# A change to a kernel

A Trainium2 kernel in raw Bass. Each change is traced through the code before it is run; then its result is given, and at the end why.

## The inputs

From the reference program:

~~~python
kernel_name = 'mk_gnn_resnorm_d2_gnn_r8_7d9b43'
_drawn_inputs = setup_inputs
def setup_inputs(seed: int=0):
    np.random.seed(seed)
    _w = jnp.asarray
    def _rec_inputs():
        import jax
        import jax.numpy as jnp
        _gk = jax.random.key(seed)
        x = 0.0001712 + 1 * jax.random.normal(jax.random.fold_in(_gk, 1), (12500, 16), jnp.float32)
        src = jax.random.randint(jax.random.fold_in(_gk, 2), (400000,), 0, 12500, jnp.int32)
        dst = jax.random.randint(jax.random.fold_in(_gk, 3), (400000,), 0, 12500, jnp.int32)
        _o = jnp.argsort(dst, stable=True)
        src = src[_o]
        dst = dst[_o]
        return (x, src, dst)
    x, src, dst = _rec_inputs()
    def _L0_gnn_setup():
        import jax, jax.numpy as jnp
        import numpy as np
        STALK_DIM = 16
        N_NODES = 6250
        N_EDGES = 50000
        HIDDEN = 64
        key = jax.random.key(seed)
        k1, k2, k3, k4 = jax.random.split(key, 4)
        d = STALK_DIM
        x = jax.random.normal(k1, (N_NODES, d), dtype=jnp.float32)
        edge_index = jax.random.randint(k2, (2, N_EDGES), 0, N_NODES, dtype=jnp.int64)
        W1 = jax.random.normal(k3, (HIDDEN, 2 * d), dtype=jnp.float32) * (1.0 / np.sqrt(2 * d))
        b1 = jnp.zeros((HIDDEN,), dtype=jnp.float32)
        W2 = jax.random.normal(k4, (d, HIDDEN), dtype=jnp.float32) * (1.0 / np.sqrt(HIDDEN))
        b2 = jnp.zeros((d,), dtype=jnp.float32)
        return {'x': x, 'edge_index': edge_index, 'W1': W1, 'b1': b1, 'W2': W2, 'b2': b2}
    _L0_gnn_all = _L0_gnn_setup()
    _L0_gnn_in = {k: v for k, v in _L0_gnn_all.items() if k in ('W1', 'b1', 'W2', 'b2')}
    del _L0_gnn_all
    def _L1_gnn_setup():
        import jax, jax.numpy as jnp
        import numpy as np
        key = jax.random.key(seed)
        k1, k2, k3, k4 = jax.random.split(key, 4)
        N, E, D = (12500, 400000, 16)
        x = jax.random.normal(k1, (N, D), dtype=jnp.float32)
        edge_index = jax.random.randint(k2, (2, E), 0, N, dtype=jnp.int64)
        s = 1.0 / np.sqrt(D)
        W1 = jax.random.normal(k3, (D, 16), dtype=jnp.float32) * s
        b1 = jnp.zeros((16,), dtype=jnp.float32)
        W2 = jax.random.normal(k4, (16, 16), dtype=jnp.float32) * s
        b2 = jnp.zeros((16,), dtype=jnp.float32)
        return {'x': x, 'edge_index': edge_index, 'W1': W1, 'b1': b1, 'W2': W2, 'b2': b2}
    _L1_gnn_all = _L1_gnn_setup()
    _L1_gnn_in = {k: v for k, v in _L1_gnn_all.items() if k in ('W1', 'b1', 'W2', 'b2')}
    del _L1_gnn_all
    return {'x': x, 'src': src, 'dst': dst, 'L0_gnn_W1': _L0_gnn_in['W1'], 'L0_gnn_b1': _L0_gnn_in['b1'], 'L0_gnn_W2': _L0_gnn_in['W2'], 'L0_gnn_b2': _L0_gnn_in['b2'], 'L1_gnn_W1': _L1_gnn_in['W1'], 'L1_gnn_b1': _L1_gnn_in['b1'], 'L1_gnn_W2': _L1_gnn_in['W2'], 'L1_gnn_b2': _L1_gnn_in['b2']}
def setup_inputs(seed=0):
    import zlib
    import numpy as np
    out = dict(_drawn_inputs(seed))
    spreads = {'L0_gnn_b1': (0.0, 0.8),
     'L0_gnn_b2': (0.0, 0.53),
     'L1_gnn_b1': (0.0, 0.1),
     'L1_gnn_b2': (0.0, 0.1)}
    factors = {}
    for name, (base, spread) in spreads.items():
        noise = np.random.default_rng([zlib.crc32(name.encode()), seed]).standard_normal(out[name].shape)
        drawn = base * np.exp(spread * noise) if base else spread * noise
        out[name] = jnp.asarray(drawn.astype(out[name].dtype))
    for name, factor in factors.items():
        out[name] = (out[name] * factor).astype(out[name].dtype)
    return out
~~~

## The kernel

This version passes the check below. Parts that the changes do not touch are left out, as marked.

~~~python
import math
import numpy as np
import concourse.bass as bass
import concourse.mybir as mybir
from contextlib import ExitStack
def ceil_div(a, b):
    return -(-a // b)
def gnn_kernel(nc, x, src, dst, mlp_w1, mlp_b1, mlp_w2, mlp_b2, gcn_w1, gcn_b1, gcn_w2, gcn_b2, out):
    F32, I32, BF16, U8 = mybir.dt.float32, mybir.dt.int32, mybir.dt.bfloat16, mybir.dt.uint8
    ALU, ACT, AX = mybir.AluOpType, mybir.ActivationFunctionType, mybir.AxisListType
    P = 128
    N, D = x.shape
# ... lines 13 to 16 left out
    NW = NB // 2
# ... lines 18 to 22 left out
    BANK = 512
# ... lines 24 to 26 left out
    CH = 8
    CPR = WID // CH
# ... lines 29 to 31 left out
    NST = 488
    assert NST * P >= (E + (CH - 1) * ROWS) // CH + ROWS * (NW - 1) + (P - 1) * NW
    LW = 512
    NONE = LW * P
    ZERO = NST * P
    FAR = 1 << 20
    BAD = (1 << 22) - 1
    G = NST // 2
# ... lines 40 to 44 left out
    HALF = NB // 2
# ... lines 46 to 53 left out
    XW = 3 * D
    RW = 3 * D + 2
    ctx = ExitStack()
    with ctx:
        ctx.enter_context(nc.allow_non_contiguous_dma(reason="small transposed weights"))
        def sb(name, shape, dt=F32, of=None):
            return (of or ctx).enter_context(nc.sbuf_tensor(name, shape, dt))
        def sem(name):
            return ctx.enter_context(nc.semaphore(name))
        def dram(name, shape, dt=F32):
            return nc.dram_tensor(name, shape, dt, kind="Internal").ap()
        dst_samples = dram("dst_samples", [P, BLOCKS])
        dst_blocks = dram("dst_blocks", [P * BLOCKS, BLOCK])
        key_rows = dram("key_rows", [EP, P])
        chunk_keys = dram("chunk_keys", [P * CPR, CH])
        dst_wide = dram("dst_wide", [P, WID], BF16)
        xd_rows = dram("xd_rows", [P * CPR, CH * XW])
        src_list = dram("src_list", [NONE, 1])
        dst_list = dram("dst_list", [NONE, 1])
# ... lines 73 to 79 stand in the diff
        before = sb("before", [P, P])
        first = sb("first", [P, P])
# ... lines 82 to 98 left out
        src_idx = sb("src_idx", [P, LW], I32)
        dst_idx = sb("dst_idx", [P, LW], I32)
# ... lines 101 to 141 left out
        pb = ExitStack()
# ... lines 143 to 165 left out
        seg_idx = sb("seg_idx", [P, COLS], I32, of=pb)
# ... lines 167 to 170 left out
        tots = sb("tots", [P, 2, NW], of=pb)
        sts_i = sb("sts_i", [P, 2, NW], I32, of=pb)
        sts = sb("sts", [P, 2, NW + 1], of=pb)
        sts_end = sb("sts_end", [P, 2, NW + 1], of=pb)
        lead = sb("lead", [P, 2, NW + 1], of=pb)
        cums = sb("cums", [P, NW], of=pb)
        shift = sb("shift", [P, 1], of=pb)
        at_src = sb("at_src", [P, NW], of=pb)
# ... lines 179 to 185 stand in the diff
        pad_c = sb("pad_c", [P, 1], of=pb)
        put_pad = sb("put_pad", [P, 1], I32, of=pb)
        val_pad = sb("val_pad", [P, 1], of=pb)
        lists = sb("lists", [P, 2, LW], of=pb)
        list_keep = sb("list_keep", [P, 2, LW], of=pb)
# ... lines 191 to 222 left out
        xs_buf = [sb(f"xs_buf{k}", [P, 2, CH, XW], of=pe_) for k in range(4)]
# ... lines 224 to 234 left out
        whole = [sb(f"whole{k}", [P, 2 * CH, 2, D], of=pe_) for k in range(2)]
# ... lines 236 to 240 left out
        msg_out = [sb(f"msg_out{k}", [P, 2, 2 * CH, RW], BF16, of=pe_) for k in range(2)]
        rel_st = [sb(f"rel_st{k}", [P, 2 * CH, 2], BF16, of=pe_) for k in range(2)]
        pe_.close()
        pf = ExitStack()
        ctx.enter_context(pf)
        got = [sb(f"got{k}", [P, 2, CH * RW], BF16, of=pf) for k in range(4)]
        lane_hot2 = [sb(f"lane_hotb{k}", [P, 2 * CH, 2 * P], BF16, of=pf) for k in range(2)]
        rel_neg2 = sb("rel_negb", [P, FAR_TILES2], of=pf)
        apart2 = sb("apartb", [P, FAR_TILES2, 2 * P], BF16, of=pf)
# ... lines 250 to 256 stand in the diff
        agg = sb("agg", [P, NB, D], of=pf)
        tmp = sb("tmp", [P, NB, D], of=pf)
        node_xt = sb("node_xt", [P, NG * P], of=pf)
        pf.close()
        ps = ctx.enter_context(nc.psum_tensor("ps", [P, 8 * BANK], F32))
# ... lines 262 to 282 left out
        ps_val = [ps[:, k * BANK:k * BANK + CH * 3 * D].rearrange("p (t c) -> p t c", c=3 * D) for k in range(4)]
# ... lines 284 to 301 left out
        list_zeroed, lists_cleared, none_cleared = sem("list_zeroed"), sem("lists_cleared"), sem("none_cleared")
# ... lines 303 to 319 left out
        xd_got = [sem(f"xd_got{k}") for k in range(4)]
# ... lines 321 to 326 left out
        lhot_ready, msgs_ready, group_done = sem("lhot_ready"), sem("msgs_ready"), sem("group_done")
        msgs_cleared, rest_ready, rel_copied, pieces_copied = sem("msgs_cleared"), sem("rest_ready"), sem("rel_copied"), sem("pieces_copied")
        pacc_ready, acc_added = sem("pacc_ready"), sem("acc_added")
        msg_stored = [sem(f"msg_stored{k}") for k in range(2)]
        got_rows = [sem(f"got_rows{k}") for k in range(4)]
        lhot2_ready = [sem(f"lhot2_ready{l}") for l in range(3)]
        pacc2_ready = [sem(f"pacc2_ready{l}") for l in range(3)]
# ... lines 334 to 338 left out
        val_copied = [sem(f"val_copied{l}") for l in range(2)]
        val_stored = [[sem(f"val_stored{l}_{k}") for k in range(2)] for l in range(2)]
        parts_ready = [sem(f"parts_ready{l}") for l in range(3)]
        nt_in, nt_ready, nt_copied, nh_ready = sem("nt_in"), sem("nt_ready"), sem("nt_copied"), sem("nh_ready")
        key_copied = sem("key_copied")
        xs_used = sem("xs_used")
# ... lines 345 to 357 left out
        flat = "a b -> (a b)"
        key_v = key_rows.rearrange(flat).rearrange("(p t) -> p t", p=P)
        dst_wide_v = dst_wide.rearrange(flat)
# ... lines 361 to 367 stand in the diff
        N_WEIGHTS = 3 * 4 + 2 + 2 + 2 + 2 + 2 * PER
        MARKS = 2 * NW + 1
        LAST = G // 4 - 1
        p3_done = sem("p3_done")
# ... lines 372 to 374 left out
        def _(sp):
# ... lines 376 to 383 left out
            sp.wait_ge(keys_ready, 1)
            sp.dma_start(key_v, key_f[:, :]).then_inc(keys_stored, 16)
# ... lines 386 to 394 stand in the diff
            sp.dma_start(dst_wide, dst_perm[:, :, :].rearrange("p j e -> p (j e)")).then_inc(sorted_stored, 16)
            sp.wait_ge(marks_put, 16 * MARKS)
            for l, of in enumerate((src_list, dst_list)):
# ... lines 398 to 400 left out
            def load_wide(row, e):
                sp.dma_start(dw_in[e][:, :], dst_wide_v[bass.ds(row * WID, WID)].partition_broadcast(P)).then_inc(dw_got[e], 16)
            def store_row(i, e):
                sp.wait_ge(rowx_copied, i * 2 + (e + 1))
                sp.dma_start(xd_v[:, bass.ds(i * 2 + e, 1), :],
# ... lines 406 to 408 left out
            with sp.Fori(0, P // 2 - 1) as i:
# ... lines 410 to 417 left out
            sp.wait_ge(turn_copied, 2)
            sp.dma_start(turn8_v, turned_8[:, :, :]).then_inc(wide_stored, 16)
# ... lines 420 to 459 stand in the diff
            sp.wait_ge(out_stored, 32)
        @block.gpsimd
        def _(pool):
# ... lines 463 to 486 left out
            def gather(into, table, index):
                return pool.indirect_dma_start(out=into, out_offset=None, in_=table,
                                               in_offset=bass.IndirectOffsetOnAxis(index, 0))
            pool.wait_ge(blocks_stored, 32)
            for s in range(PROBES):
                pool.wait_ge(probe_ready, s + 1)
                for h in range(HALF):
                    at = s % 2 * HALF + h
                    gather(found[:, h, :], dst_samples if s < 2 else dst_blocks, probe_i[:, at:at + 1]).then_inc(found_got, 16)
# ... lines 496 to 499 left out
            for c in range(COLS):
                gather(keys[0][:, c * P:(c + 1) * P], key_rows, seg_idx[:, c:c + 1]).then_inc(seg_got, 16)
            def mark(into, at, value):
                pool.indirect_dma_start(out=into, out_offset=bass.IndirectOffsetOnAxis(at, 0), in_=value, in_offset=None,
                                        bounds_check=NONE - 1, oob_is_err=False).then_inc(marks_put, 16)
            pool.wait_ge(lists_cleared, 32)
# ... lines 506 to 512 stand in the diff
            for s in range(NST):
                if s % 4 == 0:
                    pool.wait_ge(rowx_copied, 2 + s // 4)
                gather(src_key[:, s * CH:(s + 1) * CH], chunk_keys, src_idx[:, s:s + 1]).then_inc(keys_got, 16)
# ... lines 517 to 546 stand in the diff
            w1_t = mlp_w1.rearrange("o f -> f o")
            w2_t = mlp_w2.rearrange("o f -> f o")
# ... lines 549 to 570 left out
            with act.Fori(0, GROUPS // 2) as i:
# ... lines 572 to 574 left out
            def root(n):
                act.wait_ge(sqrt_in, n)
# ... lines 577 to 582 stand in the diff
                at = act.value_load(row_at[0:1, bass.ds(row, 1)], min_val=0, max_val=NW * 12 * D)
                act.activation(row_tab[e][:, :], parts[:, bass.ds(at, 12 * D)], ACT.Copy).then_inc(rtab_ready, 1)
            def copy_row(i, e, more=True, warm=True):
# ... lines 586 to 588 left out
                if warm:
                    act.wait_ge(xd_stored[e], i * 16)
                for c in range(0, COLS, 16):
                    d = min(c + 16, COLS)
                    last = act.activation(xd_out[e][:, c:d, 0:2 * D], ps_row[e][:, c:d, :], ACT.Copy)
# ... lines 594 to 613 left out
            def tables(i, q):
                for h in range(2):
                    at = act.value_load(wide_at[0:1, 0, bass.ds(i * 8 + (2 * q + h), 1)], min_val=0, max_val=NW * 12 * D)
                    last = act.activation(wide_tab[q % 2][:, h, :], parts[:, bass.ds(at, 12 * D)], ACT.Copy)
                last.then_inc(wtab_ready, 1)
            def put_x(i, q):
                s = q % 4
                act.wait_ge(px_ready, i * 4 + (q + 1))
                act.wait_ge(xd_got[s], i * 32 + (32 * (q // 4) + 32))
# ... lines 623 to 625 left out
                act.activation(pair[:, :, :, D:2 * D], xs_buf[s][:, :, :, 0:D], ACT.Copy).then_inc(x_ready, 1)
            def copy_rel(i, q):
# ... lines 628 to 630 left out
                act.activation(rel_st[q % 2][:, :, :], rel.unsqueeze(2).to_broadcast([P, 2 * CH, 2]), ACT.Copy).then_inc(rel_copied, 1)
            def far_hots(i, q):
                act.activation(rel_neg[:, :], src_rel[:, bass.ds(i * (8 * CH) + (2 * CH * q + NEAR), FAR_TILES)], ACT.Copy,
# ... lines 634 to 645 left out
            def copy_pieces(i, q):
                s = q % 2
# ... lines 648 to 654 stand in the diff
                for c, of in enumerate((whole[s], low[s])):
                    last = act.activation(msg_out[s][:, :, :, c * D:(c + 1) * D].rearrange("p s t c -> p t s c"), top_half(of), ACT.Copy)
                last.then_inc(pieces_copied, 1)
            def turn(i, q, ahead=2):
# ... lines 659 to 661 left out
                act.activation(xt[:, :], ps_t, ACT.Copy).then_inc(xt_copied, 1)
# ... lines 663 to 671 left out
                for h in range(2):
                    at = slice(h * 2 * P, (h + 1) * 2 * P)
# ... lines 674 to 680 left out
                if later(i, q, 2):
                    act.wait_ge(xs_used, i * 4 + (q - 1))
# ... lines 683 to 699 left out
            far_hots(LAST, 3)
            for q in (2, 3):
                copy_pieces(LAST, q)
            def far_hots2(l, i, q):
                act.activation(rel_neg2[:, :], dst_key[:, bass.ds(i * (8 * CH) + (2 * CH * q + NEAR2), FAR_TILES2), 0], ACT.Copy,
                               scale=-1.0).then_inc(neg2_ready, 1)
                act.wait_ge(neg2_ready, i * 4 + (l * G + q + 1))
                if l > 0 or later(i, q, 1):
                    act.wait_ge(far2_ready, i * 4 + (l * G + q))
# ... lines 709 to 711 left out
                act.wait_ge(apart2_ready, i * 4 + (l * G + q + 1))
                if later(i, q, 2):
                    act.wait_ge(pacc2_ready[l], i * 8 + (2 * q - 2))
# ... lines 715 to 721 stand in the diff
                               ACT.Copy).then_inc(key_copied, 1)
            act.wait_ge(pacc_ready, G)
            for q in range(4):
                copy_keys(0, q)
                act.wait_ge(key_copied, q + 1)
                far_hots2(0, 0, q)
            with act.Fori(1, G // 4) as i:
                for q in range(4):
                    copy_keys(i, q)
                    act.wait_ge(key_copied, i * 4 + (q + 1))
                    far_hots2(0, i, q)
            root(3)
            for l in range(2):
                act.wait_ge(nt_ready, l + 1)
                for c in range(0, NG * P, BANK):
                    e = min(c + BANK, NG * P)
                    last = act.activation(node_xt[:, c:e], ps_nt[:, c:e], ACT.Copy)
                last.then_inc(nt_copied, 1)
                act.wait_ge(parts_ready[l + 1], 1)
                def tables2(i, q):
                    for h in range(2):
                        at = act.value_load(wide_at[0:1, 1, bass.ds(i * 8 + (2 * q + h), 1)], min_val=0, max_val=NW * 6 * D)
                        last = act.activation(wide_tab2[q % 2][:, h, :], parts[:, bass.ds(at, 6 * D)], ACT.Copy)
                    last.then_inc(wtab2_ready[l], 1)
                def copy_vals(i, q, ahead=True, warm=True):
                    for h in range(2):
                        act.wait_ge(pval_ready[l], i * 8 + (2 * q + h + 1))
# ... lines 749 to 756 stand in the diff
                    copy_vals(0, q, warm=q >= 2)
                with act.Fori(1, LAST) as i:
                    for q in range(4):
                        copy_vals(i, q)
                for q in range(4):
                    copy_vals(LAST, q, ahead=q < 2)
                for q in range(4):
                    far_hots2(l + 1, 0, q)
                with act.Fori(1, G // 4) as i:
# ... lines 766 to 771 left out
        def _(pe):
# ... lines 773 to 822 left out
            def expand_row(i, e, warm=True):
# ... lines 824 to 827 left out
                for t in range(COLS):
                    for half in range(2):
                        for part in range(3):
                            at = (half * 3 + part) * 2 * D
# ... lines 832 to 848 left out
            def expand(i, q):
# ... lines 850 to 852 left out
                for h in range(2):
                    for t in range(CH):
                        for half in range(2):
                            for part in range(3):
                                at = (half * 3 + part) * 2 * D
# ... lines 858 to 861 left out
            def collect(i, q):
                s = q % 2
                pe.wait_ge(msgs_ready, i * 4 + (q + 1))
                pe.wait_ge(pieces_copied, i * 4 + (q + 1))
# ... lines 866 to 876 left out
            def turn(i, q, ahead=True):
# ... lines 878 to 886 left out
                for c in range(4):
                    rows = slice(c * 2 * D, (c + 1) * 2 * D)
# ... lines 889 to 897 left out
                for h in range(2):
                    pe.wait_ge(hid_ready, i * 8 + (2 * q + h + 1))
                    for t in range(CH):
                        at = (2 * h + t // 4) * P
                        last = mm(ps_v[:, h * CH + t, :], hid[:, t % 4, at:at + P], w2c[:, :], start=False, stop=h == 1 and t == CH - 1)
# ... lines 903 to 906 left out
            with pe.Fori(1, LAST) as i:
                for q in range(4):
                    turn(i, q)
            for q in range(4):
                turn(LAST, q, ahead=q < 3)
            for q in range(1, 4):
                collect(LAST, q)
# ... lines 914 to 920 stand in the diff
                        if warm:
# ... lines 922 to 928 stand in the diff
                        last.then_inc(pacc2_ready[l], 1)
                for q in range(4):
                    add_group(0, q, warm=q >= 2)
                with pe.Fori(1, G // 4) as i:
# ... lines 933 to 935 left out
            for l in (1, 2):
# ... lines 937 to 946 left out
                def expand_vals(i, q, warm=True):
# ... lines 948 to 950 left out
                    for h in range(2):
                        if warm:
                            pe.wait_ge(val_copied[l - 1], i * 8 + (2 * q + h - 3))
# ... lines 954 to 966 left out
        def _(dve):
# ... lines 968 to 970 left out
            def step(ins):
                done[0] += 1
                ins.then_inc(dve_done, 1)
                dve.wait_ge(dve_done, base[0] + done[0])
# ... lines 975 to 1002 left out
            def one_hots(e, col):
# ... lines 1004 to 1008 left out
                v.tensor_tensor(hot_hi[e][:, :, :], hi.to_broadcast([P, NB, T]), iota_lo[:, 0:NB, :], ALU.is_equal).then_inc(hot_ready, 1)
# ... lines 1010 to 1130 left out
            v.memset(list_keep[:, :, :], 0.0).then_inc(list_zeroed, 1)
# ... lines 1132 to 1143 left out
            at = 0
            p = 1
            while p < WID:
# ... lines 1147 to 1155 left out
                for n, k in enumerate(level):
# ... lines 1157 to 1194 left out
                    at = 1 - at
# ... lines 1196 to 1227 left out
            step(v.tensor_copy(sts[:, :, 0:NW], sts_i[:, :, :]))
            for l in range(2):
                last = v.tensor_tensor_scan(sts_end[:, l, 0:NW], ones[:, 0:NW], sts[:, l, 0:NW], 0.0, ALU.mult, ALU.add)
            step(last)
            v.tensor_copy(lead[:, :, NW:NW + 1], sts_end[:, :, NW - 1:NW])
            step(v.tensor_tensor(lead[:, :, 0:NW], sts_end[:, :, 0:NW], sts[:, :, 0:NW], ALU.subtract))
            step(v.tensor_scalar(lead[:, :, :], lead[:, :, :], float(P), None, ALU.mult))
            v.tensor_tensor(at_src[:, :], ps_fore[:, 0:NW], lead[:, 0, 0:NW], ALU.add)
            step(v.tensor_tensor_scan(small[0][:, 0:NW], ones[:, 0:NW], tots[:, 1, :], 0.0, ALU.mult, ALU.add))
            step(v.tensor_tensor(small[0][:, 0:NW], small[0][:, 0:NW], tots[:, 1, :], ALU.subtract))
            step(v.tensor_tensor(small[0][:, 0:NW], lead[:, 1, 0:NW], small[0][:, 0:NW], ALU.subtract))
            step(v.tensor_tensor(small[0][:, 0:NW], small[0][:, 0:NW], row_hot[:, :], ALU.mult))
            step(v.tensor_reduce(shift[:, :], small[0][:, 0:NW], AX.X, ALU.add))
# ... lines 1241 to 1256 stand in the diff
            v.tensor_tensor(put_pad[:, :], pad_c[:, :], small[2][:, 0:1], ALU.add)
            v.memset(val_pad[:, :], float(ZERO + 1)).then_inc(marks_ready, 1)
# ... lines 1259 to 1261 left out
            for c in range(LW // P):
                last = v.tensor_scalar(iota_w[:, c * P:(c + 1) * P], iota_f[:, :], float(c * P), None, ALU.add)
            step(last)
            for l in range(2):
# ... lines 1266 to 1271 stand in the diff
            for l in range(2):
                last = v.tensor_tensor_scan(list_val[:, l, :], list_keep[:, l, :], lists[:, l, :], 0.0, ALU.mult, ALU.add)
# ... lines 1274 to 1284 left out
            for l in range(2):
                last = v.tensor_tensor_scan(list_val[:, l, :], list_keep[:, l, :], lists[:, l, :], carry_c[:, l:l + 1], ALU.mult, ALU.add)
# ... lines 1287 to 1289 left out
            v.tensor_scalar(wide_at[0:1, 0, :], ps_wide[0][0:1, :], float(12 * D), None, ALU.mult)
            v.tensor_scalar(wide_at[0:1, 1, :], ps_wide[0][0:1, :], float(6 * D), None, ALU.mult)
            step(v.tensor_scalar(wide_at[0:1, 2, :], ps_wide[1][0:1, :], float(6 * D), None, ALU.mult))
            dve.wait_ge(vals_turned, 1)
            for l, (to, top) in enumerate(((src_idx, P * CPR - 1), (dst_idx, ZERO + P - 1))):
                last = v.tensor_scalar(to[:, :].rearrange("p (r c) -> p c r", c=LW // P),
                                       ps_list[l].rearrange("p (c r) -> p c r", r=P), -1.0, float(top), ALU.add, ALU.min)
# ... lines 1297 to 1303 stand in the diff
            v.memset(xd_out[1][:, :, :], 0.0).then_inc(xd_cleared, 1)
            def row_hots(i, e, warm=True):
                dve.wait_ge(dw_got[e], i * 16 + 16)
                if warm:
                    dve.wait_ge(rowx_ready, i * 2 + (e - 1))
                for half in range(2):
                    last = v.tensor_scalar(dst_hot[e][:, half, :], dw_in[e][:, :], slot_id[:, half:half + 1], None, ALU.is_equal)
                last.then_inc(dhot_ready, 1)
            for e in range(2):
                row_hots(0, e, warm=False)
            with dve.Fori(1, P // 2) as i:
# ... lines 1315 to 1320 left out
            dve.wait_ge(keys_got, 16 * NST)
# ... lines 1322 to 1329 left out
            v.tensor_tensor(src_rel[:, 0:n].rearrange("p (s c) -> p s c", c=CH), half_i[:, :].rearrange("p (s c) -> p s c", c=CH),
                            wide_base[:, 0:NST].unsqueeze(2).to_broadcast([P, NST, CH]), ALU.subtract).then_inc(rel_ready, 1)
# ... lines 1332 to 1352 left out
            def acc_at(i, q, h, kind):
                return dve.value_load(wide_at[0:1, kind, bass.ds(i * 8 + (2 * q + h), 1)], min_val=0, max_val=NW * 6 * D)
# ... lines 1355 to 1360 left out
            def lane_hots(i, q, piece):
                s, at = q % 2, slice(piece * 4, min(piece * 4 + 4, NEAR))
# ... lines 1363 to 1373 left out
            def turn(i, q, ahead=True, begins=True):
# ... lines 1375 to 1388 left out
                if sums:
                    at = [acc_at(i, q - 3, h, 1) for h in range(2)]
# ... lines 1391 to 1398 left out
                if ends:
                    dve.wait_ge(xs_used, i * 4 + q)
# ... lines 1401 to 1430 left out
                if ends:
                    need(b4)
                    if later(i, q, 3):
                        dve.wait_ge(pieces_copied, i * 4 + (q - 2))
                    v.tensor_tensor(whole[p][:, :, :, :], mb, pb_, ALU.subtract).then_inc(group_done, 1)
                    lane_hots(i, q - 1, 1)
                if begins:
                    need(a7)
                    v.tensor_tensor(mirr[s][:, :, ::-1, :], xw, pa_, ALU.subtract).then_inc(xs_used, 1)
                if ends:
                    dve.wait_ge(group_done, i * 4 + q)
                    v.tensor_tensor(low[p][:, :, :, :], whole[p][:, :, :, :], top_half(whole[p]), ALU.subtract).then_inc(rest_ready, 1)
# ... lines 1443 to 1449 stand in the diff
                last = v.memset(msg_out[k][:, :, :, :], 0.0)
            last.then_inc(msgs_cleared, 1)
# ... lines 1452 to 1459 left out
            with dve.Fori(1, LAST) as i:
# ... lines 1461 to 1464 left out
            base[0], done[0] = 0, begun + (LAST - 1) * LINKS * 4
            for q in range(4):
                turn(LAST, q, ahead=q < 2)
            turn(LAST, 4, ahead=False, begins=False)
            for q in range(2, 4):
                dve.wait_ge(pacc_ready, LAST * 4 + (q + 1))
                for h in range(2):
# ... lines 1472 to 1481 stand in the diff
                    if l == 0:
                        dve.wait_ge(key_copied, i * 4 + (q + 1))
                    if warm > 1:
                        dve.wait_ge(pacc2_ready[l], i * 8 + (2 * q - 2))
                    cuts = [0, 5, 9, NEAR2]
                    if warm > 0:
                        at = [acc_at(i, q - 1, h, 2) for h in range(2)]
                    for k in range(3):
                        t = slice(cuts[k], cuts[k + 1])
                        last = lanes(lane_hot2[s][:, t, :], rel[:, t, :], t.stop - t.start)
                        if k < 2 and warm > 0:
                            dve.wait_ge(pacc2_ready[l], i * 8 + (2 * q + k - 1))
                            add_at(i, q - 1, k, at[k], ps_sum[(q - 1) % 2 * 2 + k], acc2_added[l])
                    last.then_inc(lhot2_ready[l], 1)
                for q in range(4):
                    turn(0, q, warm=q)
                with dve.Fori(1, G // 4) as i:
                    for q in range(4):
                        turn(i, q)
                for h in range(2):
                    dve.wait_ge(pacc2_ready[l], LAST * 8 + (7 + h))
                    add_sums(LAST, 3, h, ps_sum[2 + h], acc2_added[l], 2)
                dve.wait_ge(acc2_added[l], 2 * G)
# ... lines 1505 to 1518 left out
            step(v.tensor_reduce(agg[:, :, :], acc_v, AX.X, ALU.add))
            step(v.tensor_tensor(agg[:, :, :], agg[:, :, :], per_node(dis), ALU.mult))
# ... lines 1521 to 1526 stand in the diff
            for l in (1, 2):
                step(v.memset(acc[:, :], 0.0))
# ... lines 1529 to 1532 left out
                def expand_hots(i, q, warm=True):
                    dve.wait_ge(sw2_got[l - 1][q], i * 16 + 16)
                    if warm:
                        dve.wait_ge(pval_ready[l - 1], i * 8 + (2 * q - 2))
                    for half in range(2):
                        last = v.tensor_scalar(wide_hot2[q % 2][:, half, :], sw_in2[q][:, :], slot_id[:, half:half + 1], None, ALU.is_equal)
# ... lines 1539 to 1544 left out
                dve.wait_ge(pval_ready[l - 1], 2 * G)
                dve.wait_ge(val_copied[l - 1], 2 * G)
# ... lines 1547 to 1574 left out
~~~

## The check

Each version is built for the chip and then run in the instruction-level simulator with its race detector on. The run must end, and the outputs must be finite and agree with the reference within bounds. A version can fail by a data race, a semaphore race, a deadlock, NaN or inf, wrong values, a read of memory that it has not written, or a refusal by the build. The simulator fills memory that was never written with NaN and refuses most reads of bytes that still belong to an earlier tile.

## Change 1, to the kernel above

~~~diff
--- before.py
+++ after.py
@@ -73,7 +73,6 @@
         src_wide = dram("src_wide", [LW, CH * P], BF16)
         src_byte = dram("src_byte", [LW, CH * P], U8)
         msg_rows = dram("msg_rows", [ZERO + P, CH * RW], BF16)
-        val_rows = dram("val_rows", [ZERO + P, CH * 3 * D], BF16)
         ident = sb("ident", [P, P])
         ident_b = sb("ident_b", [P, P], BF16)
         ones = sb("ones", [P, P])
@@ -179,7 +178,6 @@
         at_dst = sb("at_dst", [P, NW], of=pb)
         none_at = sb("none_at", [P, NW], of=pb)
         put_src = sb("put_src", [P, NW], I32, of=pb)
-        put_dst = sb("put_dst", [P, NW], I32, of=pb)
         val_src = sb("val_src", [P, NW], of=pb)
         val_dst = sb("val_dst", [P, NW], of=pb)
         pad_f = sb("pad_f", [P, NW + 1], of=pb)
@@ -250,7 +248,7 @@
         sw_in2 = [sb(f"sw_inb{k}", [P, 2 * CH * P], U8, of=pf) for k in range(4)]
         wide_hot2 = [sb(f"wide_hotb{k}", [P, 2, 2 * CH * P], BF16, of=pf) for k in range(2)]
         wide_tab2 = [sb(f"wide_tabb{k}", [P, 2, 6 * D], BF16, of=pf) for k in range(2)]
-        val_out = [sb(f"val_out{k}", [P, 2, CH, 3 * D], BF16, of=pf) for k in range(2)]
+        val_out = [sb(f"val_out{k}", [P, 2, CH, RW], BF16, of=pf) for k in range(2)]
         node_h = sb("node_h", [P, NBP, D], of=pf)
         node_t = sb("node_t", [P, NB, D], of=pf)
         rest_t = sb("rest_t", [P, NB, D], of=pf)
@@ -361,7 +359,6 @@
         src_wide_v = src_wide.rearrange(flat)
         xd_v = xd_rows.rearrange(flat).rearrange("(s e c) -> e s c", e=P, c=COLS * XW)
         msg_v = msg_rows[0:ZERO, :].rearrange("(s p) c -> p s c", p=P)
-        val_v = val_rows[0:ZERO, :].rearrange("(s p) c -> p s c", p=P)
         turn_v = src_wide_v.rearrange("(t k p) -> k t p", k=P, p=P)
         src_byte_v = src_byte.rearrange(flat)
         turn8_v = src_byte_v.rearrange("(t k p) -> k t p", k=P, p=P)
@@ -386,9 +383,6 @@
             sp.wait_ge(list_zeroed, 1)
             for to in (src_list, dst_list):
                 sp.dma_start(to.rearrange("(p c) o -> p (c o)", p=P), list_keep[:, 0, :]).then_inc(lists_cleared, 16)
-            zero_b = list_keep[:, :, :].rearrange("p l c -> p (l c)").bitcast(BF16)
-            sp.dma_start(msg_rows[ZERO:ZERO + P, :], zero_b[:, 0:CH * RW]).then_inc(none_cleared, 16)
-            sp.dma_start(val_rows[ZERO:ZERO + P, :], zero_b[:, 0:CH * 3 * D]).then_inc(none_cleared, 16)
             sp.wait_ge(sorted_ready, 1)
             sp.dma_start(chunk_keys.rearrange("(p c) k -> p (c k)", p=P), sorted_keys[:, :]).then_inc(sorted_stored, 16)
             sp.wait_ge(sorted_ready, 2)
@@ -420,40 +414,41 @@
             sp.wait_ge(wide_stored, 32)
             def load_src(to, got_it, g, of=src_wide_v):
                 sp.dma_start(to[:, :], of[bass.ds(g * (2 * CH * P), 2 * CH * P)].partition_broadcast(P)).then_inc(got_it, 16)
-            def store_msgs(i, q):
-                sp.wait_ge(msgs_ready, i * 4 + (q + 1))
-                sp.wait_ge(pieces_copied, i * 4 + (q + 1))
-                sp.dma_start(msg_v[:, bass.ds(i * 8 + 2 * q, 2), :],
-                             msg_out[q % 2][:, 0, :, :].rearrange("p (s t) c -> p s (t c)", s=2)).then_inc(msg_stored[q % 2], 16)
             for q in range(4):
                 load_src(sw_in[q], sw_got[q], q)
             for q in range(4):
                 sp.wait_ge(whot_ready, q + 1)
                 load_src(sw_in[q], sw_got[q], q + 4)
-            store_msgs(0, 0)
             with sp.Fori(1, LAST) as i:
                 for q in range(4):
                     sp.wait_ge(whot_ready, i * 4 + (q + 1))
                     load_src(sw_in[q], sw_got[q], i * 4 + (q + 4))
-                    store_msgs(i, q - 3)
-            for q in range(-3, 4):
-                store_msgs(LAST, q)
+            def load_rows(l, i, q, warm=True):
+                if warm:
+                    sp.wait_ge(pacc2_ready[l], i * 8 + (2 * q - 6))
+                    if l == 0:
+                        sp.wait_ge(key_copied, i * 4 + (q - 3))
+                sp.dma_start(got[q][:, :, :], msg_v[:, bass.ds(i * 8 + 2 * q, 2), :]).then_inc(got_rows[q], 16)
+            def load_all(l):
+                for q in range(4):
+                    load_rows(l, 0, q, warm=False)
+                with sp.Fori(1, G // 4) as i:
+                    for q in range(4):
+                        load_rows(l, i, q)
+            sp.wait_ge(p3_done, 1)
+            for k in range(2):
+                sp.wait_ge(msg_stored[k], 32 * (G // 2))
+            load_all(0)
             for l in range(2):
-                def store_vals(i, q):
-                    sp.wait_ge(val_copied[l], i * 8 + (2 * q + 2))
-                    sp.dma_start(val_v[:, bass.ds(i * 8 + 2 * q, 2), :],
-                                 val_out[q % 2][:, :, :, :].rearrange("p s t c -> p s (t c)")).then_inc(val_stored[l][q % 2], 16)
-                if l == 0:
-                    sp.wait_ge(p3_done, 1)
                 for q in range(4):
                     load_src(sw_in2[q], sw2_got[l][q], q, src_byte_v)
                 with sp.Fori(0, LAST) as i:
                     for q in range(4):
                         sp.wait_ge(whot2_ready[l], i * 4 + (q + 1))
                         load_src(sw_in2[q], sw2_got[l][q], i * 4 + (q + 4), src_byte_v)
-                        store_vals(i, q)
-                for q in range(4):
-                    store_vals(LAST, q)
+                for k in range(2):
+                    sp.wait_ge(val_stored[l][k], 32 * (G // 2))
+                load_all(l + 1)
             sp.wait_ge(out_ready, 1)
             sp.dma_start(out[0:(NB - 1) * P, :].rearrange(by_lo, l=P), agg[:, 0:NB - 1, :]).then_inc(out_stored, 16)
             sp.dma_start(out[(NB - 1) * P:N, :], agg[0:TAIL, NB - 1, :]).then_inc(out_stored, 16)
@@ -506,7 +501,7 @@
             pool.wait_ge(marks_ready, 1)
             for b in range(NW):
                 mark(src_list, put_src[:, b:b + 1], val_src[:, b:b + 1])
-                mark(dst_list, put_dst[:, b:b + 1], val_dst[:, b:b + 1])
+                mark(dst_list, put_src[:, b:b + 1], val_dst[:, b:b + 1])
             mark(dst_list, put_pad[:, :], val_pad[:, :])
             pool.wait_ge(sorted_stored, 32)
             pool.wait_ge(idx_ready, 1)
@@ -517,30 +512,32 @@
             for e in range(2):
                 pool.wait_ge(xd_stored[e], 16 * (P // 2))
             pool.wait_ge(wide_stored, 32)
-            for g in range(G):
-                if g >= 4:
-                    pool.wait_ge(xs_used, g - 3)
-                for h in range(2):
-                    gather(xs_buf[g % 4][:, h, :, :].rearrange("p t c -> p (t c)"), xd_rows,
-                           src_idx[:, 2 * g + h:2 * g + h + 1]).then_inc(xd_got[g % 4], 16)
-            def gather_rows(l, table, width):
+            def scatter(index, rows):
+                return pool.indirect_dma_start(out=msg_rows, out_offset=bass.IndirectOffsetOnAxis(index, 0), in_=rows, in_offset=None)
+            LAG = 7
+            pool.wait_ge(none_cleared, 16 * (NST // 4))
+            for g in range(G + LAG):
+                if g < G:
+                    if g >= 4:
+                        pool.wait_ge(xs_used, g - 3)
+                    for h in range(2):
+                        gather(xs_buf[g % 4][:, h, :, :].rearrange("p t c -> p (t c)"), xd_rows,
+                               src_idx[:, 2 * g + h:2 * g + h + 1]).then_inc(xd_got[g % 4], 16)
+                if g >= LAG:
+                    j = g - LAG
+                    pool.wait_ge(msgs_ready, j + 1)
+                    pool.wait_ge(pieces_copied, j + 1)
+                    for h in range(2):
+                        scatter(dst_idx[:, 2 * j + h:2 * j + h + 1],
+                                msg_out[j % 2][:, 0, h * CH:(h + 1) * CH, :].rearrange("p t c -> p (t c)")).then_inc(msg_stored[j % 2], 16)
+            for l in range(2):
+                for k in range(4):
+                    pool.wait_ge(got_rows[k], 16 * (G // 4) * (l + 1))
                 for g in range(G):
-                    if g >= 4:
-                        pool.wait_ge(pacc2_ready[l], 2 * (g - 4) + 2)
-                        if l == 0:
-                            pool.wait_ge(key_copied, g - 3)
                     for h in range(2):
-                        gather(got[g % 4][:, h, 0:CH * width], table,
-                               dst_idx[:, 2 * g + h:2 * g + h + 1]).then_inc(got_rows[g % 4], 16)
-            pool.wait_ge(p3_done, 1)
-            pool.wait_ge(none_cleared, 32)
-            for k in range(2):
-                pool.wait_ge(msg_stored[k], 16 * (G // 2))
-            gather_rows(0, msg_rows, RW)
-            for l in (1, 2):
-                for k in range(2):
-                    pool.wait_ge(val_stored[l - 1][k], 16 * (G // 2))
-                gather_rows(l, val_rows, 3 * D)
+                        pool.wait_ge(val_copied[l], 2 * g + h + 1)
+                        scatter(dst_idx[:, 2 * g + h:2 * g + h + 1],
+                                val_out[g % 2][:, h, :, :].rearrange("p t c -> p (t c)")).then_inc(val_stored[l][g % 2], 16)
         @block.scalar
         def _(act):
             act.wait_ge(weights_cleared, 1)
@@ -577,6 +574,12 @@
                 act.activation(st[1][:, :], st[0][:, :], ACT.Sqrt).then_inc(sqrt_out, 1)
             root(1)
             root(2)
+            act.wait_ge(list_zeroed, 1)
+            rows_flat = msg_rows[0:ZERO, :].rearrange("(p n) c -> p (n c)", p=P)
+            zero_b = list_keep[:, :, :].rearrange("p l c -> p (l c)").bitcast(BF16)
+            span = 4 * CH * RW
+            for c in range(0, NST * CH * RW, span):
+                act.dma_start(rows_flat[:, c:c + span], zero_b[:, 0:span]).then_inc(none_cleared, 16)
             act.wait_ge(at_ready, 1)
             act.wait_ge(xd_cleared, 1)
             def row_table(row, e):
@@ -648,7 +651,7 @@
                 act.wait_ge(rest_ready, i * 4 + (q + 1))
                 if later(i, q, 2):
                     act.wait_ge(pacc_ready, i * 4 + (q - 1))
-                    act.wait_ge(msg_stored[s], i * 32 + 16 * (q // 2))
+                    act.wait_ge(msg_stored[s], i * 64 + 32 * (q // 2))
                 else:
                     act.wait_ge(msgs_cleared, 1)
                 act.activation(msg_out[s][:, 0, :, 3 * D], dst_rel[:, bass.ds(i * (8 * CH) + 2 * CH * q, 2 * CH)], ACT.Copy)
@@ -715,7 +718,7 @@
                 act.activation(lane_hot2[q % 2][:, NEAR2:, :], apart2[:, :, :], ACT.Relu, scale=-1.0,
                                bias=ones[:, 0:1]).then_inc(far2_ready, 1)
             def copy_keys(i, q):
-                act.wait_ge(got_rows[q], i * 32 + 32)
+                act.wait_ge(got_rows[q], i * 16 + 16)
                 rel = got[q][:, :, :].rearrange("p h (t c) -> p h t c", c=RW)[:, :, :, 3 * D]
                 to = dst_key[:, bass.ds(i * (8 * CH) + 2 * CH * q, 2 * CH), :]
                 act.activation(to.rearrange("p (h t) k -> p h t k", h=2), rel.unsqueeze(3).to_broadcast([P, 2, CH, 2]),
@@ -749,8 +752,8 @@
                         if h == 1 and ahead:
                             tables2(i, q + 2)
                         if h == 0 and warm:
-                            act.wait_ge(val_stored[l][q % 2], i * 32 + 16 * (q // 2))
-                        act.activation(val_out[q % 2][:, h, :, :], ps_val[q % 2 * 2 + h], ACT.Copy).then_inc(val_copied[l], 1)
+                            act.wait_ge(val_stored[l][q % 2], i * 64 + 32 * (q // 2))
+                        act.activation(val_out[q % 2][:, h, :, 0:3 * D], ps_val[q % 2 * 2 + h], ACT.Copy).then_inc(val_copied[l], 1)
                 for q in range(2):
                     tables2(0, q)
                 for q in range(4):
@@ -914,7 +917,7 @@
             def sums(l):
                 def add_group(i, q, warm=True):
                     s = q % 2
-                    pe.wait_ge(got_rows[q], i * 32 + (l * G * 8 + 32))
+                    pe.wait_ge(got_rows[q], i * 16 + (l * G * 4 + 16))
                     pe.wait_ge(lhot2_ready[l], i * 4 + (q + 1))
                     pe.wait_ge(far2_ready, i * 4 + (l * G + q + 1))
                     for h in range(2):
@@ -922,7 +925,7 @@
                             pe.wait_ge(acc2_added[l], i * 8 + (2 * q + h - 3))
                         for t in range(CH):
                             for half in range(2):
-                                at = t * (RW if l == 0 else 3 * D)
+                                at = t * RW
                                 last = mm(ps_sum[q % 2 * 2 + h][:, half * 3 * D:(half + 1) * 3 * D],
                                           lane_hot2[s][:, h * CH + t, half * P:(half + 1) * P], got[q % 4][:, h, at:at + 3 * D],
                                           start=t == half == 0, stop=t == CH - 1 and half == 1)
@@ -1241,16 +1244,15 @@
             step(v.tensor_tensor(shift[:, :], shift[:, :], ps_fore[:, NW:NW + 1], ALU.add))
             step(v.tensor_scalar(at_dst[:, :], cums[:, :], shift[:, :], None, ALU.add))
             v.tensor_tensor(put_src[:, :], at_src[:, :], none_at[:, :], ALU.add)
-            v.tensor_tensor(put_dst[:, :], at_dst[:, :], none_at[:, :], ALU.add)
             step(v.tensor_scalar(small[1][:, 0:1], lane[:, :], float(CPR), 1.0, ALU.mult, ALU.add))
             v.tensor_scalar(val_src[:, :], rear[:, 0:NW], small[1][:, 0:1], None, ALU.add)
-            v.tensor_scalar(val_dst[:, :], at_src[:, :], 1.0, None, ALU.add)
-            step(v.tensor_scalar(pad_f[:, 0:NW], sts[:, 1, 0:NW], float(P), None, ALU.mult))
-            step(v.tensor_tensor(pad_f[:, 0:NW], pad_f[:, 0:NW], tots[:, 1, :], ALU.is_equal))
+            v.tensor_scalar(val_dst[:, :], at_dst[:, :], 1.0, None, ALU.add)
+            step(v.tensor_scalar(pad_f[:, 0:NW], sts[:, 0, 0:NW], float(P), None, ALU.mult))
+            step(v.tensor_tensor(pad_f[:, 0:NW], pad_f[:, 0:NW], tots[:, 0, :], ALU.is_equal))
             step(v.tensor_scalar(pad_f[:, 0:NW], pad_f[:, 0:NW], float(FAR), None, ALU.mult))
-            step(v.tensor_tensor(pad_f[:, 0:NW], pad_f[:, 0:NW], tots[:, 1, :], ALU.add))
-            v.tensor_copy(pad_f[:, NW:NW + 1], lead[:, 1, NW:NW + 1])
-            step(v.tensor_tensor(pad_f[:, 0:NW], pad_f[:, 0:NW], lead[:, 1, 0:NW], ALU.add))
+            step(v.tensor_tensor(pad_f[:, 0:NW], pad_f[:, 0:NW], tots[:, 0, :], ALU.add))
+            v.tensor_copy(pad_f[:, NW:NW + 1], lead[:, 0, NW:NW + 1])
+            step(v.tensor_tensor(pad_f[:, 0:NW], pad_f[:, 0:NW], lead[:, 0, 0:NW], ALU.add))
             step(v.tensor_tensor(pad_f[:, :], pad_f[:, :], ident[:, 0:NW + 1], ALU.mult))
             step(v.tensor_reduce(pad_c[:, :], pad_f[:, :], AX.X, ALU.add))
             step(v.tensor_scalar(small[2][:, 0:1], lane[:, :], float(NW), float(FAR), ALU.is_gt, ALU.mult))
@@ -1266,6 +1268,7 @@
                 last = v.tensor_scalar(ended[:, l, :], iota_w[:, :], end_c[:, l:l + 1], None, ALU.is_ge)
             last.then_inc(ended_ready, 1)
             dve.wait_ge(lists_loaded, 32)
+            dve.wait_ge(none_cleared, 16 * (NST // 4))
             v.tensor_scalar(list_keep[:, :, :], lists[:, :, :], 0.0, None, ALU.is_equal)
             step(v.tensor_scalar(lists[:, :, :], lists[:, :, :], 1.0, None, ALU.max))
             v.tensor_reduce(list_end[:, 2:4], list_keep[:, :, :], AX.X, ALU.min)
@@ -1297,7 +1300,6 @@
             last.then_inc(idx_ready, 1)
             dve.wait_ge(idx_ready, 1)
             dve.wait_ge(sorted_stored, 32)
-            dve.wait_ge(none_cleared, 32)
             dve.sem_inc(at_ready, 1)
             v.memset(xd_out[0][:, :, :], 0.0)
             v.memset(src_key[:, NST * CH:], 0.0)
@@ -1443,7 +1445,7 @@
                     lane_hots(i, q - 1, 2)
                     dve.wait_ge(rest_ready, i * 4 + q)
                     if later(i, q, 3):
-                        dve.wait_ge(msg_stored[p], i * 32 + 16 * ((q - 1) // 2))
+                        dve.wait_ge(msg_stored[p], i * 64 + 32 * ((q - 1) // 2))
                     v.tensor_tensor(msg_out[p][:, :, :, 2 * D:3 * D].rearrange("p s t c -> p t s c"), low[p][:, :, :, :],
                                     top_half(low[p]), ALU.subtract).then_inc(msgs_ready, 1)
             for k in range(2):
@@ -1472,10 +1474,9 @@
                     add_sums(LAST, q, h, ps_acc[h], acc_added, 1)
             dve.wait_ge(acc_added, 2 * G)
             for k in range(2):
-                dve.wait_ge(msg_stored[k], 16 * (G // 2))
+                dve.wait_ge(msg_stored[k], 32 * (G // 2))
             dve.sem_inc(p3_done, 2)
             def collect(l):
-                width = RW if l == 0 else 3 * D
                 def turn(i, q, warm=2):
                     s = q % 2
                     rel = dst_key[:, bass.ds(i * (8 * CH) + 2 * CH * q, 2 * CH), :]
@@ -1521,6 +1522,8 @@
             step(v.tensor_tensor(agg[:, :, :], agg[:, :, :], node_x[:, 0:NB, :], ALU.add))
             step(v.tensor_scalar(agg[:, :, :], agg[:, :, :], 0.0, None, ALU.max))
             step(v.tensor_tensor(agg[:, :, :], agg[:, :, :], node_x[:, 0:NB, :], ALU.add))
+            for k in range(2):
+                step(v.memset(val_out[k][:, :, :, :], 0.0))
             step(v.memset(node_h[:, :, :], 0.0))
             step(layernorm(3, node_h[:, 0:NB, :], agg[:, :, :]))
             v.tensor_copy(node_x[:, 0:NB, :], node_h[:, 0:NB, :]).then_inc(nt_in, 1)
~~~

### Trace

1. Hunks in order.
 - `val_rows`, `val_v` and `put_dst` go. `val_out` widens from 3*D=48 to RW=50 columns.
 - SP loses the zero stores of rows ZERO.., `store_msgs` and `store_vals`. It gains `load_rows`/`load_all`, which read `msg_v` into `got`.
 - Pool marks `dst_list` at `put_src`. Its row gathers become scatters into `msg_rows`, seven groups behind the x gathers.
 - ACT zero-fills `msg_rows[0:ZERO]`. `msg_stored` and `val_stored` thresholds double, `got_rows` ones halve.
 - PE steps `got` by RW.
 - DVE swaps marks and pads to source order, moves the `none_cleared` wait, and clears `val_out`.

2. Do the index lists still describe the right map? Before, `dst_list` held, at destination positions, `at_src+1`; now, at source positions, `at_dst+1`. Both run consecutively over one segment, so this is the inverse map. Scanning with `list_keep` adds one per slot after a mark, and `-1.0`, `min top` finish it. A slot behind a partly filled source window must not scatter into a real row: `pad_f` now uses `sts[:, 0]`, `tots[:, 0]`, `lead[:, 0]`, so `val_pad = ZERO+1` starts there and gives rows ZERO, ZERO+1, .... A full or empty window gets FAR and `bounds_check=NONE - 1` drops it. The map holds.

3. Is the zero fill of the right size? ZERO = 488*128 rows, so `rows_flat` has 488*400 = 195200 columns. The span is 4*8*50 = 1600, giving 122 DMAs, and 16*(488//4) = 1952 matches. `zero_b` has 2*512*2 = 2048 bf16 columns, so 1600 fit. ACT waits `list_zeroed`; DVE waits 1952 before `v.tensor_scalar(list_keep...)` overwrites the source; Pool waits 1952 before its scatters. Destination slots that no scatter names stay zero, relation column included, as the ZERO rows gave before.

4. Could that DVE wait hang? ACT issues the fills after `root(2)`, which waits `sqrt_in` 2. The DVE line that raises it is left out. Before the change ACT already needed `root(2)` before `at_ready`, so it came without any row table; whether it stands before `lists_loaded` is not printed, and no printed line contradicts it.

5. Does the LAG loop lock up? `xs_buf` is four deep. At g=7 Pool needs `xs_used` 4, which DVE gives in `turn(3)`; scatter 0 then needs `msgs_ready` 1, given by an earlier turn, and `pieces_copied` 1, for which DVE's `turn(3)` itself waits before it raises `xs_used`. DVE's wait in that turn, `msg_stored[0] >= 32`, comes after the `xs_used` increment. ACT's `copy_pieces(2)` also waits 32; since pieces 2 and 3 of LAST trail the last turn, it appears to fall in a later turn. In general `turn(q)` ends by waiting for scatter q-3, issued at g=q+4, which needs `xs_used` q+1 from that same turn, already given. At g=243 scatter 236 goes; g=244..250 issue 237..243 with no gather. Seven is the largest lag that works, and it works.

6. Thresholds of `msg_stored`. Each group adds 32 to its parity. ACT, group 4i+q: i=1, q=-2 waits 32 (group 2 needs group 0). DVE, LAST, q=4: 3840+32 = 3872 = 121*32, groups 1..241, correct for group 243. The final 32*122 = 3904 equals all. Group j+2 scatters only after messages that waited for group j, so no other group's increments can fill a count.

7. `got_rows`: G=244, so 61 loads per buffer per layer, 976 counts. PE waits i*16 + l*976 + 16, ACT i*16+16. Pool waits 976*(l+1) before overwriting `msg_rows`, so scatters follow all reads of that layer. Reuse of `got[q]` waits `pacc2_ready` 8i+2q-6, the second half of the group four before (2 at i=1, q=0), and, for l=0, `key_copied` 4i+q-3. A next layer's first four loads follow `val_stored[l]` at 3904, whose values depend on the sums just ended.

8. First load: SP waits `p3_done` and both `msg_stored` at 3904, so the overlay of `got` on the earlier buffers is covered. SP issues `load_all(0)` before `sw_in2`; the sums do not use `sw_in2`, so there is no cycle. In the value loop SP waits `whot2_ready` only; `val_stored` guards `val_out` from ACT directly. Trips: Fori(0, 60) loads groups 4..243, and `load_all` runs to l=2.

9. `val_out` columns 48 and 49: who writes them? DVE's `v.memset(val_out[k]...)`, stepped before `nt_in`. ACT writes 0:48 later through `nt_ready` and the parts chain, and Pool reads after `val_copied`. The `val_stored` wait i*64+32*(q//2) at q=2 is 32, group 0, and at i=1, q=0 is 64, groups 0 and 2. The next layer's first use follows through SP's wait and load. This write has its order.

10. Shapes: the scatter source is [128, 400] and a `msg_rows` row is 400; the index is [128, 1], at most ZERO+127, inside ZERO+P rows. `got` is [P, 2, 400], equal to the two rows loaded. PE at `t * RW` ends at 7*50+48 = 398. `val_out` grows 128 bytes in all, small.

11. Do scatters overlap one another? Real rows are unique by the inverse map. Trash rows repeat: after the last window the list climbs to ZERO+127 and clamps, so trailing steps write row ZERO+127 from many partitions and consecutive DMAs, with nothing between h=0 and h=1. The Trainium skill's DMA page says DMAs on one queue are not ordered and a repeated index keeps one writer. Is the content ever used? `msg_v` takes `msg_rows[0:ZERO, :]`, and no other reader remains, so values cannot change. A detector that follows each index could still report a write-write overlap. The passing `mark` scatters also go back to back into one tensor without waits, but at distinct rows, so they do not settle this.

12. Weighing. Counts, lags and buffer reuse all close. The remaining risk is the unordered writes of the trash row (B); the hidden place of `sqrt_in` 2 is a smaller one (D). The riskiest new access is the scatter into `msg_rows`, closed for real rows by the `none_cleared` and `got_rows` waits, and for trash rows only by never being read. A pass is forecast, with moderate confidence.

Verdict before the run: it passes the check (chance of passing: 64 in 100).

### Result

The version failed with a data race.

~~~text
RaceCondition: Single-core race (core 0)
WRITE(msg_rows) without proper synchronization with prior op WRITE(msg_rows) that updates msg_stored0 to 3536, but this WRITE only waited on msg_stored0 >= 3520. Both are SDMA packets (numbered per (queue, engine) ring, over the whole run, in the order their producers registered them): prior is packet #1720 on SWDGE queue 0 (qPoolDynamic) engine 15; current is packets on SWDGE queue 0 (qPoolDynamic) engines 0,1,2,3,4,5,6,7,8,9,10,11,12,13,14,15 (#1721 on engine 0): one is a single packet on engine 15 and the other is sprayed over several engines, of which that one is not known to move, alone,  [cut]
Prior Instruction I-6466 :  PL DMACopy out=[dt.bfloat16@msg_rows_set:[[400, 62592], [1, 400]]] in=[dt.bfloat16@msg_out0_set:[[1600, 128], [1, 400]], dt.int32@dst_idx_set+440:[[512, 128], [1, 1]], R[Pool_last_index_6464]] queue=qPoolDynamic mode=Copy oob_is_err=True cce_op=AluOpType.bypass single_packet=False ant_dge_precooked=False  update:S[msg_stored0]+=16
Current Instruction I-6469 :  PL DMACopy out=[dt.bfloat16@msg_rows_set:[[400, 62592], [1, 400]]] in=[dt.bfloat16@msg_out0_set+400:[[1600, 128], [1, 400]], dt.int32@dst_idx_set+441:[[512, 128], [1, 1]], R[Pool_last_index_6467]] queue=qPoolDynamic mode=Copy oob_is_err=True cce_op=AluOpType.bypass single_packet=False ant_dge_precooked=False  update:S[msg_stored0]+=16
~~~

## Trying a fix

Step 11 found it: I-6466 and I-6469 are `scatter` h=0 and h=1 of group 220 (`dst_idx` columns 440, 441), likely both naming row ZERO+127. I-6466 raises `msg_stored0` to 3536; I-6469 waited only for 3520 = 110*32. Padding writes must be dropped.

~~~diff
--- before.py
+++ after.py
@@ -514,5 +514,6 @@
             pool.wait_ge(wide_stored, 32)
             def scatter(index, rows):
-                return pool.indirect_dma_start(out=msg_rows, out_offset=bass.IndirectOffsetOnAxis(index, 0), in_=rows, in_offset=None)
+                return pool.indirect_dma_start(out=msg_rows, out_offset=bass.IndirectOffsetOnAxis(index, 0), in_=rows, in_offset=None,
+                                               bounds_check=ZERO - 1, oob_is_err=False)
             LAG = 7
             pool.wait_ge(none_cleared, 16 * (NST // 4))
~~~

Indices from ZERO up are dropped, as `mark` drops its FAR ones, so no two scatters name one row; real rows are unique. Both the message and the value scatters use this helper. `msg_v` ends at ZERO, so no value changes, and semaphore counts stay if a dropped row still counts. The risks are trailing scatters with every row dropped, the unit of the bound on a 400-column table, and a later fault in the value layers that this one hid. Chance of passing: 77 in 100.

The patched version passed the check.

The run confirms that the padding rows, from row ZERO up, were the fault: with writes to them dropped, messages and values both pass; nothing was run on a chip. It does not confirm the try's guess of row ZERO+127. The pads behind each partly filled window and those after the last window all start again at row ZERO, so columns 440 and 441 may share an unclamped padding row instead, and the message names no row. The patch cures it, adds no wait and gives up nothing of the change; rows ZERO.. of `msg_rows` merely stay allocated. The forecast's "no two scatters name one row" holds only within one pass: both value layers rewrite the same rows, ordered by the `got_rows` waits.

## Why change 1 failed

The DMA page of the Trainium skill gives the deciding rule: a later DMA's write is not ordered after an earlier DMA's write, even on one queue, without a wait on the first one's completion semaphore. Before the change the padding indices of `dst_idx` were only read through, by gathers, and `msg_rows` was written by plain stores to disjoint rows, so a repeated row did no harm.

On a chip the values should be unharmed (not run): the skill page has one writer's data land in a repeated row, and `msg_v` reads only `msg_rows[0:ZERO, :]`.

The trace in hindsight. Step 11 asked "Is the content ever used?" and noted that a detector "could still report a write-write overlap", yet step 12 let the absence of a reader outweigh the absence of an order. The stated failure is a data race, and the check runs with its race detector on, so unread DRAM rows count too. The printed lines sufficed: the clamp to `ZERO + P - 1`, Pool's single `msgs_ready` and `pieces_copied` wait per group, and the step's own citation, which leaves two writes on one queue unordered.

Step 12 did name this as the larger remaining risk; it should have forecast a failure on it. The recounts of 1952, 3872, 3904 and 976 hold, and the lag argument in step 5 stands: scatter q-3 needs `xs_used` q+1, already given in that turn. The smaller hang worry of step 4 did not come true: the patched version ran to its end.

To carry over. When a gather becomes a scatter, check whether padding or clamped indices repeat a destination row across DMAs that no wait separates. Writes to a dump row that nobody reads can still fail a race check. Order the writes by a wait, give them distinct rows, or drop those indices by the bounds check; inside one DMA no wait can stand, so there distinct or dropped indices help.
